# A change to a kernel

A Trainium2 kernel in raw Bass. Each change is traced through the code before it is run; then its result is given, and at the end why.

## The inputs

From the reference program:

~~~python
kernel_name = 'mk_macaron_d1_jaxref_r4_a535d3'
~~~

The reference program's inputs, by name, type and shape:

~~~text
L0_attn_x: float32 [1, 4096, 256]
L0_attn_WQ: float32 [16, 16, 256]
L0_attn_WK: float32 [16, 16, 256]
L0_attn_WV: float32 [16, 16, 256]
L0_attn_WO: float32 [16, 256, 16]
L0_ffn_W_exp: float32 [256, 1024]
L0_ffn_b_exp: float32 [1024]
L0_ffn_up_weights: float32 [10, 512, 2, 2]
L0_ffn_up_bias: float32 [1024]
L0_ffn_down_weights: float32 [10, 512, 2, 2]
L0_ffn_W_con: float32 [1024, 256]
L0_ffn_b_con: float32 [256]
L0_ffn_down_bias: float32 [256]
~~~

## The kernel

This version passes the check below. Parts that the changes do not touch are left out, as marked.

~~~python
import concourse.bass as bass
from concourse import mybir
from contextlib import ExitStack
f32 = mybir.dt.float32
f32r = mybir.dt.float32r
i32 = mybir.dt.int32
bf16 = mybir.dt.bfloat16
ALU = mybir.AluOpType
ACT = mybir.ActivationFunctionType
AX = mybir.AxisListType
S, D, H, DH = 4096, 256, 16, 16
HID, STAGES = 1024, 10
P = 128
TILE = 512
NT = S // TILE
NB = S // P
BT = TILE // P
DK = D // P
HB = HID // P
INNER = 7
DV = DH + 1
PARTS = 2
# ... lines 23 to 25 left out
SC = GROUPS * DH
# ... lines 27 to 29 left out
ORDER = [5, 4, 3, 2, 1, 0, 6, 7]
# ... lines 31 to 33 left out
LAST = {j: max(n for n, (a, _) in enumerate(CH) if a == j) for j in range(NT)}
# ... lines 35 to 37 left out
NU = len(UNITS)
UNIT_N = H * NU
GROUP = 3
GROUP_N = UNIT_N // GROUP + 1
VALUES_BEHIND = 3
FINAL_BEHIND = 3
S_BANKS = 3
P_BUFFERS = 8
C_BUFFERS = 6
FOLD_WIDTHS = (256,)
# ... lines 48 to 53 stand in the diff
H_AHEAD = 7
MX0_FIRST = (BT - 1) * BT
LAST_LEFT = len(MX0[NT - 2]) - 4
SLICE = 2 * 16
# ... lines 58 to 65 left out
def place(j):
    return (j + 2) % NT
W_LEN = w_offset(INNER)
MU_ORDER = (0, 2, 1, 3)
# ... lines 70 to 76 stand in the diff
        X = sb("X", [P, NB, D])
        OA = sb("OA", [P, NB, D])
        V = sb("V", [P, NB, H, DV])
        KT = sb("KT", [P, S])
        QT = sb("QT", [P, S])
        PG = sb("PG", [P, HB, TILE])
        PB = [PG[:, i, :] for i in range(P_BUFFERS)]
        VH = sb("VH", [P, NB, DV])
        MU, MUL = sb("MU", [P, DK, HID]), sb("MUL", [P, DK, HID])
        MD = sb("MD", [P, HB, D])
        WQ, WK, WO = (sb(n, [P, DK, D]) for n in ("WQ", "WK", "WO"))
        XN = sb("XN", [P, BT, D])
        XTH, XTL = (sb(n, [P, DK, TILE]) for n in ("XTH", "XTL"))
        X2 = sb("X2", [P, PARTS, DK, TILE])
        X2H, X2L = X2[:, 0, :, :], X2[:, 1, :, :]
        W2 = sb("W2", [P, PARTS, 3, DK, D])
        WH, WL = W2[:, 0, :, :, :], W2[:, 1, :, :, :]
        G = PG
        SP3 = [OA[:, 16 + 4 * i:20 + 4 * i, :].rearrange("p a b -> p (a b)")
               .rearrange("p (k t) -> p k t", k=PARTS) for i in range(4)]
        XN2A = OA[:, 0:BT, :]
        OS3 = sb("OS3", [P, O_BUFFERS, P])
        OS = [OS3[:, i, :] for i in range(O_BUFFERS)]
        MASK = sb("MASK", [P, TILE + 3 * P], bf16)
# ... lines 101 to 107 left out
        OB = sb("OB", [P, D])
        OB2 = OS3[:, 0:D // P, :].rearrange("p a b -> p (a b)")
        BNS = sb("BNS", [P, NB, 6])
        LN = sb("LN", [P, 4, NB])
        MEAN = sb("MEAN", [P, NB])
        RSTD = sb("RSTD", [P, NB])
        MXP = sb("MXP", [P, NB, NT])
        NEGM = sb("NEGM", [P, NB // 2])
        MP = sb("MP", [P, 2, PARTS, NB // 2])
        MT = [sb(f"MT{i}", [P, Q32]) for i in range(2)]
        PS = ctx.enter_context(nc.psum_tensor("PS", [P, 8 * 512], f32))
# ... lines 119 to 122 left out
        def y_bank(b, y=None):
            return bank((4 if y == Y_W0 else 6) + b % 2, D)
# ... lines 125 to 127 left out
            TURNS += h[:H_AHEAD] + ([("qk", (t - 1) * 4 + w) for w in range(4)] if t else []) + h[H_AHEAD:]
        def turn_bank(kind, i):
            return 2 + TURNS.index((kind, i)) % 2
        def before_in_bank(kind, i):
# ... lines 132 to 139 stand in the diff
        g_ = G[:, :, :].rearrange("p a b -> p (a b)")
        def wide(i):
# ... lines 142 to 147 stand in the diff
        FOLD_A = 2 * HB * (D + 1)
        FU, FD = fold_scratch(oa), fold_scratch(vv)
        V_TAIL = NB * H * DV - DK * D
        WV = vv[:, V_TAIL:V_TAIL + DK * D].rearrange("p (k d) -> p k d", k=DK)
        BW = D + 1
        WE = g_[:, 0:HB * BW].rearrange("p (b d) -> p b d", b=HB)
        WC = MD
# ... lines 155 to 157 left out
        AT = oa[:, FOLD_A:FOLD_A + HID]
        def wc_block(b):
            return WC[:, b, :]
        o_parts = nc.dram_tensor("o_parts", [H, Q32, S], f32).ap()
        scratch = {n: nc.dram_tensor(f"{n}_parts", [PARTS, H * DH, S], f32).ap() for n in "qk"}
        const_rdy, dve_seq, pool_seq = sem("const_rdy"), sem("dve_seq"), sem("pool_seq")
        in_up, in_down = ([sem(f"{n}{s}") for s in range(INNER)] for n in ("in_up", "in_down"))
        in_we, in_wc, in_d, in_proj, in_bias = (
            sem(n) for n in ("in_we", "in_wc", "in_d", "in_proj", "in_bias"))
        x_in = [sem(f"x_in{t}") for t in range(NT)]
        a_up, a_down = sem("a_up"), sem("a_down")
        fold_ps, mix_a, mix_v, mu_ps, mu_ev, mu_low, xt_high = (
            sem(n) for n in ("fold_ps", "mix_a", "mix_v", "mu_ps", "mu_ev", "mu_low", "xt_high"))
        at_ps, at_ev, md_ps, md_ev, gb_rdy, ob_rdy = (
            sem(n) for n in ("at_ps", "at_ev", "md_ps", "md_ev", "gb_rdy", "ob_rdy"))
        bns_done, ln_step, var_rdy, std_rdy = sem("bns_done"), sem("ln_step"), sem("var_rdy"), sem("std_rdy")
        xn_rdy, tr_ps, xt_rdy, xb_rdy = sem("xn_rdy"), sem("tr_ps"), sem("xt_rdy"), sem("xb_rdy")
        ot_rdy, x2_half = sem("ot_rdy"), sem("x2_half")
        w_high, w_low, x2_high, x2_rdy = sem("w_high"), sem("w_low"), sem("x2_high"), sem("x2_rdy")
        os_out = [sem(f"os_out{i}") for i in range(O_BUFFERS)]
        ld_o = [sem(f"ld_o{i}") for i in range(2)]
        h_ps, gelu_done, y_ps, y_ev = sem("h_ps"), sem("gelu_done"), sem("y_ps"), sem("y_ev")
        qk_ps, hi_done, parts_done = (
            sem(n) for n in ("qk_ps", "hi_done", "parts_done"))
        parts_out = [sem(f"parts_out{i}") for i in range(4)]
        v_ps, v_ev = sem("v_ps"), sem("v_ev")
        att_init = sem("att_init")
        ld_ck, ld_cq, ld_nk, ld_nq = ([sem(f"ld_{n}{t}") for t in range(NT)] for n in ("ck", "cq", "nk", "nq"))
        m_ld = [sem("m_ld0"), sem("m_ld1")]
        m_ld_n = [sem("m_ld_n0"), sem("m_ld_n1")]
        st_ps, exp_done, masked, pv_done = sem("st_ps"), sem("exp_done"), sem("masked"), sem("pv_done")
        mx_copied, fold_step, mx_folded = sem("mx_copied"), sem("fold_step"), sem("mx_folded")
        vh_rdy = [sem(f"vh_rdy{t}") for t in range(NT)]
# ... lines 191 to 196 stand in the diff
            return 2 * t - 1 if t else 0
        def seq_p(t):
            return 2 * t + 2 if t < NT - 1 else 2 * NT - 1
        def seq_f2(k):
# ... lines 201 to 208 left out
        def mx0_beside(t):
            late = [(t - 2, i) for i in range(MX0_FIRST, len(MX0[t - 2]))] if t >= 2 else []
            soon = [(t - 1, i) for i in range(min(MX0_FIRST, len(MX0[t - 1])))] if 1 <= t < NT else []
            if t == NT - 1:
                soon = soon[:LAST_LEFT]
            if t == NT:
                late = [(NT - 2, i) for i in range(LAST_LEFT, len(MX0[NT - 2]))]
            return [late[i:i + 2] for i in range(0, len(late), 2)], soon
        def pair(late, place):
            k = ("h5", "qk", "h7", "v").index(place)
            return late[k] if k < len(late) else []
        def beside_y(late, soon, t, b):
            left = [item for p in late[3 if t == NT - 1 else 4:] for item in p] if t < NT else []
            return (left[BT:] + soon)[BT * (b - 1):BT * b] if b else left[0:BT]
        x_v = x.rearrange("(t b p) d -> t p b d", p=P, b=BT)
        def tile_blocks(t):
            return slice(t * BT, (t + 1) * BT)
        def block_at(t, b):
            return slice(t * BT + b, t * BT + b + 1)
# ... lines 228 to 241 left out
        def mix_steps(down):
            order = (9, 8, 7) if down else (7, 8, 9)
            wt = DD if down else DU
            for k, s in enumerate(order):
# ... lines 246 to 251 left out
        def mix_src(down, k, b):
            if k == 0:
                return wc_block(b) if down else bank(b, BW)
            w = D if down else BW
            return (T0, T1)[k % 2][:, b, 0:w]
        def mix_dst(down, k, b):
            w = D if down else BW
            return (T1, T0)[k % 2][:, b, 0:w]
        O_SUM = bank(O_BANK, P)
# ... lines 261 to 270 left out
        VALUES_IN, first = [], 0
        for g in range(GROUP_N):
            last = min(GROUP * (g + 1) - VALUES_BEHIND, UNIT_N) if g < GROUP_N - 1 else UNIT_N
            stop = next((u + 1 for u in range(first, last) if ends_tile(u)), last)
            VALUES_IN.append(range(first, stop))
            first = stop
        def tile_ended(n):
            h, n = divmod(n, NCH)
            return [(h, j) for j in range(NT) if 0 <= h < H and LAST[j] == n]
# ... lines 280 to 288 left out
        COPY_N = {u: n for n, u in enumerate(u for u in range(MX_UNITS) if copied(u))}
# ... lines 290 to 294 left out
        def split_items(i):
            h, grp = divmod(i, 2)
            first, last = (LAST[ORDER[FIRST_ROWS - 1]] + 1) * BT if grp else 0, NU if grp else (
                LAST[ORDER[FIRST_ROWS - 1]] + 1) * BT
            return [h * NU + m - MX_AHEAD for m in range(first, last) if h * NU + m >= MX_AHEAD]
        def split_group(i):
            return split_items(i)[-1] // GROUP + 1
        def splits_in(g):
            return [(i, k) for i in range(1, 2 * H) for k in range(4) if split_group(i) + k // GROUP == g]
# ... lines 304 to 319 left out
        def _(sp):
# ... lines 321 to 332 left out
            for b, d in ((b_con, OB[:, :]), (down_b, OB2)):
                sp.dma_start(d, b.rearrange("(o d) -> o d", o=1).to_broadcast([P, D])).then_inc(in_bias, 16)
            for d, w in ((WQ, wq), (WK, wk), (WV, wv), (WO, wo)):
                sp.dma_start(d[:, :, :], w.rearrange("(k p) n -> p k n", p=P)).then_inc(in_proj, 16)
            def load_k(kt, h, c, sig):
                ts, hs = slice(c * TILE, (c + 1) * TILE), slice(h * DH, (h + 1) * DH)
                sp.dma_start(kt[0:2 * DH, ts], scratch["k"][0:2, hs, ts]).then_inc(sig, 16)
                sp.dma_start(kt[2 * DH:3 * DH, ts], scratch["k"][0:1, hs, ts]).then_inc(sig, 16)
            def load_q(qt, h, j, sig):
                ts, hs = slice(j * TILE, (j + 1) * TILE), slice(h * DH, (h + 1) * DH)
                to = slice(place(j) * TILE, (place(j) + 1) * TILE)
                sp.dma_start(qt[0:2 * DH, to], scratch["q"][0:1, hs, ts].to_broadcast([2, DH, TILE])).then_inc(sig, 16)
                sp.dma_start(qt[2 * DH:3 * DH, to], scratch["q"][1:2, hs, ts]).then_inc(sig, 16)
            def load_m(i):
                g = i % 2
                sp.wait_ge(mt_ev, i + 1)
                half = NB // 2
                c0 = (1 - g) * (S // 2)
                for to, sig in ((CQ, m_ld[g]), (NQ, m_ld_n[g])) if i >= 2 * (H - 1) else ((CQ, m_ld[g]),):
# ... lines 352 to 354 left out
            def store_sums(h, j):
                q = h * NT + RANK[j]
                sp.wait_ge(os_ev, q + 1)
                sp.dma_start(o_parts[h, :, j * TILE:(j + 1) * TILE].rearrange("v (b t) -> b v t", b=BT),
                             OS[q % O_BUFFERS][:, :]).then_inc(os_out[q % O_BUFFERS], 16)
            def load_sums(k):
                j = tile_at(k)
                q = (H - 1) * NT + k
# ... lines 363 to 365 left out
                ts = slice(j * TILE, (j + 1) * TILE)
                for i in range(DK):
                    hs = slice(i * P // DH, (i + 1) * P // DH)
                    sp.dma_start(OT[k % 2][:, i, :], o_parts[hs, 0:DH, ts]).then_inc(ld_o[k % 2], 16)
                    sp.dma_start(SUMS[k % 2][:, i, :], o_parts[hs, DH:DV, ts].to_broadcast([P // DH, DH, TILE])
                                 ).then_inc(ld_o[k % 2], 16)
            def store_part(t, w):
                part = PART_AT[w]
                sp.wait_ge(parts_done, t * 4 + w + 1 + FREE_QK)
                dst = scratch["q" if part < 2 else "k"][:, (part % 2) * P:(part % 2 + 1) * P, t * TILE:(t + 1) * TILE]
# ... lines 376 to 395 left out
            for s in range(-AHEAD, H * NCH + 3):
                for i in range(1, 2 * H):
# ... lines 398 to 400 left out
                j, c = CH[n] if h < H - 1 else (0, 1)
# ... lines 402 to 409 left out
                j, c = CH[n] if 0 <= h < H - 1 else (0, 1)
# ... lines 411 to 419 left out
                for h, j in tile_ended(s - 3):
                    if h == H - 1 and RANK[j] < 2:
# ... lines 422 to 430 left out
            for g in range(2):
                sp.wait_ge(m_ld[g], 16 * BT * H)
                sp.wait_ge(m_ld_n[g], 16 * BT)
        @block.gpsimd
        def _(pool):
# ... lines 436 to 444 left out
            nc.gpsimd.affine_select(out=MASK[:, :], in_=MASK[:, :], compare_op=ALU.is_ge, fill=-1e30, base=3 * P,
                                    pattern=[[-1, TILE + 3 * P]], channel_multiplier=1).then_inc(const_rdy, 1)
# ... lines 447 to 452 left out
            inner_product(nc.gpsimd, FD, link, in_down)
            pool.sem_inc(a_down, 1)
            def add_bias(t, n):
                pool.wait_ge(xn_rdy, n + 1)
# ... lines 457 to 464 stand in the diff
                    pool.sem_inc(passed[0], 1)
                nc.gpsimd.tensor_copy(VH[:, c * BT:(c + 1) * BT, :],
                                      V[:, c * BT:(c + 1) * BT, h, :]).then_inc(vh_rdy[c], 1)
# ... lines 468 to 475 left out
            def fold(u):
# ... lines 477 to 480 left out
                for k, w in enumerate(FOLD_WIDTHS):
                    done = steps + 3 * k
                    d = c[:, w:2 * w]
                    nc.gpsimd.tensor_tensor(d, d, c[:, 0:w], ALU.subtract).then_inc(fold_step, 1)
# ... lines 485 to 487 left out
                    last = nc.gpsimd.tensor_tensor(c[:, 0:w], d, c[:, 0:w], ALU.add)
                    if w != FOLD_WIDTHS[-1]:
                        last.then_inc(fold_step, 1)
                        pool.wait_ge(fold_step, done + 3)
                last.then_inc(mx_folded, 1)
            def copies_v_in(g):
                for u in group_units(g - 2) if g >= 2 else ():
                    h, _, j, c, k = unit(u)
                    if j == NT - 1 and k == BT - 1 and h < H - 1:
# ... lines 497 to 503 stand in the diff
                for u in items_in(g):
                    if copied(u):
                        fold(u)
                copies_v_in(g)
            def low_hidden(k):
                for b in range(HB):
                    pool.wait_ge(gelu_done, (k + NT) * HB + b + 1 + FREE_H)
                    nc.gpsimd.tensor_tensor(GL[:, b, :].bitcast(f32r), G[:, b, :], GH[:, b, :], ALU.subtract
                                            ).then_inc(gl_rdy, 1)
# ... lines 513 to 516 left out
        def _(act):
            act.sem_inc(gelu_done, FREE_H)
# ... lines 519 to 524 left out
            def std(k, cols):
                act.wait_ge(var_rdy, k + 1)
                nc.scalar.activation(LN[:, 3, cols], LN[:, 2, cols], ACT.Sqrt).then_inc(std_rdy, 1)
            def mix_a_side(down, stages, blocks=range(HB)):
                for k, b, ia, ib, wa, wb in mix_steps(down):
# ... lines 530 to 535 left out
                    nc.scalar.activation(TT[:, b, 0:D if down else BW], mix_src(down, k, ia), ACT.Copy,
                                         scale=wa).then_inc(mix_a, 1)
            std(0, slice(0, 2 * BT))
            act.wait_ge(in_d, 16)
            mix_a_side(0, (0, 1, 2))
            for n, i in enumerate(MU_ORDER):
# ... lines 542 to 547 stand in the diff
                    act.wait_ge(h_ps, n * HB + b + 1)
                    src = bank(turn_bank("h", n * HB + b) if isinstance(n, int) and n < NT else 2 + b % 4)
                    if n >= NT:
# ... lines 551 to 556 stand in the diff
                for i in range(2):
                    act.wait_ge(at_ps, i + 1)
                    nc.scalar.activation(AT[:, i * 512:(i + 1) * 512], bank(6 + i), ACT.Copy).then_inc(at_ev, 1)
                for i in range(4):
                    act.wait_ge(md_ps, i + 1)
                    nc.scalar.activation(MD[:, 2 * i:2 * i + 2, :].rearrange("p a b -> p (a b)"), bank(5 + i % 3), ACT.Copy,
                                         scale=0.5).then_inc(md_ev, 1)
            def high_weights():
                act.wait_ge(in_proj, 64)
                for i, w in enumerate((WQ, WK, WV)):
                    nc.scalar.activation(WH[:, i, :, :].bitcast(f32r), w[:, :, :], ACT.Copy
                                         ).then_inc(w_high, 1)
            def high_parts(t):
                for w in range(4):
                    act.wait_ge(parts_out[w], t * 16 + 16)
                    act.wait_ge(qk_ps, t * 4 + w + 1)
                    nc.scalar.activation(SP3[w][:, 0, :].bitcast(f32r), bank(turn_bank("qk", t * 4 + w)), ACT.Copy).then_inc(hi_done, 1)
            def take_v(t, blocks=range(BT)):
                for b in blocks:
                    act.wait_ge(v_ps, t * BT + b + 1)
                    nc.scalar.activation(V[:, t * BT + b, :, 0:DH],
                                         y_bank(b).rearrange("p (h v) -> p h v", v=DH), ACT.Copy
                                         ).then_inc(v_ev, 1)
# ... lines 580 to 585 stand in the diff
                    nc.scalar.activation(EXP_FIRST[:, :], ident[:, 0:1], ACT.Exp)
                    act.wait_ge(tr_ps, seq_p(t - 1) + 1)
                    nc.scalar.activation(X2H[:, 1, :].bitcast(f32r), bank(1), ACT.Copy).then_inc(x2_half, 1)
                if t == 0:
# ... lines 590 to 595 left out
                    gelus(0, 0, range(6, H_AHEAD))
                elif t < NT:
                    gelus(t, t, range(H_AHEAD))
                if t:
# ... lines 600 to 610 stand in the diff
                _, _, j, c, k = unit(u)
                q0 = P * k if j == c else 0
                if u >= P_BUFFERS:
                    act.wait_ge(pv_done, u - P_BUFFERS + 1)
                act.wait_ge(st_ps, u + 1)
                nc.scalar.activation(PB[u % P_BUFFERS][:, q0:TILE], bank(s_bank(u))[:, q0:TILE],
                                     ACT.Exp, scale=1.0 / DH ** 0.5).then_inc(exp_done, 1)
            def copy_maxima(u):
# ... lines 619 to 625 left out
                nc.scalar.activation(COPY[n % C_BUFFERS], bank(mx_bank(u)), ACT.Copy).then_inc(mx_copied, 1)
            def take_sums(u):
# ... lines 628 to 632 left out
                nc.scalar.activation(OS[q % O_BUFFERS][:, :], O_SUM, ACT.Copy).then_inc(os_ev, 1)
            for g in range(GROUP_N):
# ... lines 635 to 637 left out
                    if copied(u):
                        copy_maxima(u)
                for u in VALUES_IN[g]:
                    if ends_tile(u):
# ... lines 642 to 651 stand in the diff
            seq = [0]
            def link(ins):
                seq[0] += 1
                ins.then_inc(dve_seq, 1)
# ... lines 656 to 671 left out
            def finish_stats(k, cols, w, done, before_std=None, here=False):
# ... lines 673 to 675 left out
                L = [LN[:, i, 0:w] for i in range(4)]
                me, mo = BNS[:, cols, 1], BNS[:, cols, 4]
                ve, vo = BNS[:, cols, 2], BNS[:, cols, 5]
                dve.wait_ge(bns_done, done)
                nc.vector.tensor_tensor(L[0], me, mo, ALU.add)
                step(nc.vector.tensor_tensor(L[1], me, mo, ALU.subtract), 1)
                nc.vector.tensor_scalar(MEAN[:, cols], L[0], 0.5, None, ALU.mult)
                step(nc.vector.tensor_tensor(L[2], L[1], L[1], ALU.mult), 2)
                step(nc.vector.tensor_tensor(L[0], ve, vo, ALU.add), 3)
                step(nc.vector.tensor_scalar(L[1], L[0], 1.0 / D, EPS, ALU.mult, ALU.add), 4)
# ... lines 686 to 688 left out
                if here:
                    dve.wait_ge(var_rdy, k + 1)
                    r, v = RSTD[:, cols], L[2]
                    link(nc.vector.tensor_scalar(r.bitcast(i32), v.bitcast(i32), 1, None, ALU.logical_shift_right))
                    link(nc.vector.tensor_scalar(r.bitcast(i32), r.bitcast(i32), -1, RSQRT_BITS, ALU.mult, ALU.add))
                    for n in range(3):
                        link(nc.vector.tensor_tensor(L[0], r, r, ALU.mult))
                        link(nc.vector.scalar_tensor_tensor(L[1], L[0], -0.5, v, ALU.mult, ALU.mult))
                        last = nc.vector.scalar_tensor_tensor(r, L[1], 1.5, r, ALU.add, ALU.mult)
                        if n < 2:
                            link(last)
                    step(last, 5)
# ... lines 701 to 703 left out
                step(nc.vector.reciprocal(RSTD[:, cols], L[3]), 5)
            def normalize(dst, t, before):
                if before is not None:
                    dve.wait_ge(tr_ps, before)
                for b in range(BT):
                    last = nc.vector.tensor_scalar(
                        dst[:, b, :], X[:, block_at(t, b), :].rearrange("p o d -> p (o d)"),
                        MEAN[:, block_at(t, b)], RSTD[:, block_at(t, b)], ALU.subtract, ALU.mult)
                last.then_inc(xn_rdy, 1)
            def mix_v_side(down, stages, blocks=range(HB)):
                for i, (k, b, ia, ib, wa, wb) in enumerate(mix_steps(down)):
# ... lines 715 to 719 left out
                    nc.vector.scalar_tensor_tensor(mix_dst(down, k, b), mix_src(down, k, ib), wb,
                                                   TT[:, b, 0:D if down else BW], ALU.mult, ALU.add
                                                   ).then_inc(mix_v, 1)
            def scale_down():
                for k, b, ia, ib, wa, wb in mix_steps(1):
                    if k == 0:
                        nc.vector.tensor_scalar(TT[:, b, 0:D], mix_src(1, 0, ia), wa, None, ALU.mult).then_inc(mix_a, 1)
            def take_transposed_parts(t, seq):
                dve.wait_ge(tr_ps, seq + 1)
                b = tr_bank(seq) * 512
                src = PS[:, b:b + DK * 512].rearrange("p (k t) -> p k t", k=DK)
                nc.vector.tensor_copy(XTH[:, :, :].bitcast(f32r), src).then_inc(xt_high, 1)
                dve.wait_ge(xt_high, t + 1)
                nc.vector.tensor_tensor(XTL[:, :, :].bitcast(f32r), src, XTH[:, :, :], ALU.subtract
                                        ).then_inc(xt_rdy, 1)
            finish_stats(0, slice(0, 2 * BT), 2 * BT, 2 * BT)
# ... lines 736 to 739 left out
            def projected_parts(t):
                dve.wait_ge(tr_ps, seq_p(t) + 1)
                src = PS[:, 0:DK * 512].rearrange("p (k t) -> p k t", k=DK)
                nc.vector.tensor_copy(X2H[:, :, :].bitcast(f32r), src).then_inc(x2_high, 1)
                dve.wait_ge(x2_high, t + 1)
                nc.vector.tensor_tensor(X2L[:, :, :].bitcast(f32r), src, X2H[:, :, :], ALU.subtract
                                        ).then_inc(xt_rdy, 1)
            def projected_parts_last(t):
# ... lines 748 to 750 left out
                nc.vector.tensor_tensor(X2L[:, 0, :].bitcast(f32r), bank(0), X2H[:, 0, :], ALU.subtract
                                        ).then_inc(x2_rdy, 1)
                dve.wait_ge(x2_half, 1)
                nc.vector.tensor_tensor(X2L[:, 1, :].bitcast(f32r), bank(1), X2H[:, 1, :], ALU.subtract
                                        ).then_inc(xt_rdy, 1)
            def low_projections():
                for i, w in enumerate((WQ, WK, WV)):
                    dve.wait_ge(w_high, i + 1)
                    nc.vector.tensor_tensor(WL[:, i, :, :].bitcast(f32r), w[:, :, :], WH[:, i, :, :], ALU.subtract
                                            ).then_inc(w_low, 1)
            def low_weights():
                for n, i in enumerate(MU_ORDER):
                    cols = slice((i % 2) * 512, (i % 2 + 1) * 512)
                    dve.wait_ge(mu_ev, n + 1)
                    nc.vector.tensor_tensor(MUL[:, i // 2, cols].bitcast(f32r), bank(2 + n), MU[:, i // 2, cols],
                                            ALU.subtract).then_inc(mu_low, 1)
            def split_step(g, grp, k):
                i = 2 * g + grp
                nb = NB // 2
# ... lines 770 to 776 left out
                else:
# ... lines 778 to 780 left out
                    elif k == 2:
                        ins = nc.vector.tensor_tensor(mp[1].bitcast(f32r), r, mp[0], ALU.subtract)
# ... lines 783 to 785 left out
            def residual_block(t, y, b, beside=()):
                for item in beside:
                    maximum0(*item)
                dve.wait_ge(y_ps, y * BT + b + 2)
                xb = X[:, block_at(t, b), :].rearrange("p o d -> p (o d)")
                nc.vector.tensor_tensor(xb, y_bank(b, y), xb, ALU.add).then_inc(y_ev, 1)
# ... lines 792 to 795 left out
            def low_parts(t, beside):
                for w in range(4):
                    u = t * 4 + w
                    dve.wait_ge(hi_done, u + 1)
                    nc.vector.tensor_tensor(SP3[w][:, 1, :].bitcast(f32r), bank(turn_bank("qk", u)), SP3[w][:, 0, :],
                                            ALU.subtract).then_inc(parts_done, 1)
                    if w == 1:
                        for item in beside:
                            maximum0(*item)
            def maximum0(j, i):
                n, qs = MX0[j][i]
                maximum(MX0_START[j] + i, n, qs)
            def maximum(seq, n, qs, b=None):
                j, c = CH[n]
                b = 4 + qs % 2 if b is None else b
# ... lines 811 to 821 left out
            for t in range(NT + 1):
                late, soon = mx0_beside(t)
                if t == 0:
                    low_weights()
                    dve.wait_ge(mix_v, 3 * HB)
                    nc.vector.tensor_tensor(GB[:, :], T1[:, :, D], UB, ALU.add).then_inc(gb_rdy, 1)
# ... lines 828 to 834 left out
                else:
                    finish_stats(t + 1, slice((t - 1) * BT, t * BT), BT, NB + t * BT,
                                 here=t < NT)
                    normalize(XN2A, t - 1, seq_p(t - 2) + 1 if t > 1 else None)
                    for item in beside[2:]:
                        maximum0(*item)
# ... lines 841 to 844 left out
                for item in pair(late, "h5") if t < NT else late[0] + late[1]:
                    maximum0(*item)
# ... lines 847 to 853 left out
                if t:
                    low_parts(t - 1, pair(late, "qk") if t < NT else ())
                if t < NT:
                    for item in pair(late, "h7"):
                        maximum0(*item)
# ... lines 859 to 863 left out
                if t < NT:
                    for item in pair(late, "v") if t != NT - 1 else ():
                        maximum0(*item)
                    dve.wait_ge(xb_rdy, t + 1)
                    for b in range(BT):
                        beside = beside_y(late, soon, t, b)
                        residual_block(t, t, b, beside[:2] if b == BT - 1 else beside)
                        if t:
                            dve.wait_ge(y_ev, t * BT + b + 1 + FREE_Y)
                            stats(t, b)
                        if t == 0 and b == 1:
                            finish_stats(1, slice(2 * BT, NB), NB - 2 * BT, NB)
# ... lines 876 to 884 stand in the diff
                _, n, j, c, qs = unit(max_item(u))
                dve.wait_ge(mx_folded, COPY_N[u] + 1)
                nc.vector.tensor_reduce(MXP[:, BT * place(j) + qs, c:c + 1], COPY[COPY_N[u] % C_BUFFERS][:, 0:FOLD_WIDTHS[-1]],
                                        AX.X, ALU.max).then_inc(mx_red, 1)
# ... lines 889 to 898 left out
            def scaled(k):
                dve.wait_ge(ld_o[k % 2], 16 * 2 * DK * (k // 2 + 1))
# ... lines 901 to 903 left out
            def projected(k, y):
                t = tile_at(k)
                for b in range(BT):
                    residual_block(t, y, b)
                residual_stats(t, y)
                finish_stats(k + NT + 2, tile_blocks(t), BT, 2 * NB + k * BT + BT, here=k == 0)
# ... lines 910 to 918 stand in the diff
                scaled(k + 1)
                projected(k + 1, y_w(k + 1))
                normalize(XN, tile_at(k + 1), seq_f2(k) + 1)
                dve.wait_ge(xb_rdy, k + NT + 1)
# ... lines 923 to 930 left out
        def _(pe):
            mm = nc.tensor.matmul
            pe.sem_inc(y_ps, 1)
# ... lines 934 to 936 left out
            for b in range(HB):
                mm(bank(b, BW), AU[:, b * P:(b + 1) * P], WE[:, b, :], start=True, stop=True).then_inc(fold_ps, 1)
            pe.wait_ge(mix_v, HB)
            def transposes(src, src_rdy, n, seq):
# ... lines 941 to 943 left out
                for k in range(DK):
                    for b in range(BT):
                        last = nc.tensor.transpose(bank(tr_bank(seq) + k)[:, b * P:(b + 1) * P],
                                                   src[:, b, k * P:(k + 1) * P], ident[:, :])
                last.then_inc(tr_ps, 1)
            def turn_free(kind, i):
                before = before_in_bank(kind, i)
                if before and before[0] == "h":
                    pe.wait_ge(gelu_done, before[1] + 1 + FREE_H)
                elif before:
                    pe.wait_ge(parts_done, before[1] + 1 + FREE_QK)
            def fold_down():
                pe.wait_ge(a_down, 1)
                for i in range(2):
                    for k in range(4):
                        b = 4 * i + k
                        last = nc.tensor.transpose(PS[:, (6 + i) * 512 + k * P:(6 + i) * 512 + (k + 1) * P],
                                                   AD[:, b * P:(b + 1) * P], ident[:, :])
                    last.then_inc(at_ps, 1)
                pe.wait_ge(at_ev, 2)
                pe.wait_ge(mix_v, 6 * HB)
                for i in range(4):
                    if i == 3:
                        pe.wait_ge(md_ev, 1)
                    for k in range(2):
                        b = 2 * i + k
                        last = mm(bank(5 + i % 3)[:, k * D:(k + 1) * D], AT[:, b * P:(b + 1) * P],
                                  T1[:, b, 0:D], start=True, stop=True)
                    last.then_inc(md_ps, 1)
            def up_block(b, dst, beside=()):
                for k in range(DK):
                    for w, x in ((MU, XTH), (MU, XTL), (MUL, XTH)):
                        last = mm(dst, w[:, k, b * P:(b + 1) * P].bitcast(f32r), x[:, k, :].bitcast(f32r),
                                  start=(k == 0 and x is XTH and w is MU), stop=(k == DK - 1 and w is MUL))
                    if k < DK - 1:
                        for item in beside:
                            maximum0(*item)
                last.then_inc(h_ps, 1)
            def v_blocks(t, behind_v, beside=()):
                pe.wait_ge(xt_rdy, seq_p(t) + 1)
                for b in range(BT):
                    if b == 2:
                        for item in beside:
                            maximum0(*item)
# ... lines 988 to 993 left out
                    cols = slice(b * P, (b + 1) * P)
                    for k in range(DK):
                        high, low = WH[:, 2, k, :], WL[:, 2, k, :]
                        for i, (x, wt) in enumerate(((X2H, high), (X2H, low), (X2L, high))):
                            last = mm(y_bank(b), x[:, k, cols].bitcast(f32r), wt.bitcast(f32r),
                                      start=(k == 0 and i == 0), stop=(k == DK - 1 and i == 2))
                    last.then_inc(v_ps, 1)
            def y_block(b, lhs, rhs, nk, beside=(), y=None):
                for k in range(nk):
                    last = mm(y_bank(b, y), lhs[:, k, b * P:(b + 1) * P], rhs[:, k, :],
                              start=(k == 0), stop=(k == nk - 1))
                    if k % 4 == 3:
# ... lines 1006 to 1011 stand in the diff
                    for loaded in (ld_nk[j], ld_nq[j], ld_ck[j], ld_cq[j]):
                        pe.wait_ge(loaded, SLICE)
                pe.wait_ge(mx_red, seq + 1)
                n, qs = MX0[j][i]
                maximum(seq, n, qs, 4 + qs % 2, QT[:, :], KT[:, :], P)
            def maximum(seq, n, qs, b, q=NQ, k=NK, rows=SC):
                j, c = CH[n]
                w = (qs + 1) * P if j == c else TILE
                mm(bank(b, w), q[0:rows, (BT * place(j) + qs) * P:(BT * place(j) + qs + 1) * P].bitcast(f32r),
                   k[0:rows, c * TILE:c * TILE + w].bitcast(f32r), start=True, stop=True).then_inc(mx_ps, 1)
# ... lines 1022 to 1032 left out
            for n, i in enumerate(MU_ORDER):
                pe.wait_ge(mix_v, 2 * HB + 4 * (i % 2) + 4)
                for k in range(4):
                    last = nc.tensor.transpose(bank(2 + n)[:, k * P:(k + 1) * P],
                                               T1[:, (i % 2) * 4 + k, (i // 2) * P:(i // 2 + 1) * P], ident[:, :])
                last.then_inc(mu_ps, 1)
            for t in range(NT + 1):
                late, soon = mx0_beside(t)
                if t < NT:
                    pe.wait_ge(xt_rdy, seq_f(t) + 1)
                    for b in range(H_AHEAD):
# ... lines 1044 to 1048 left out
                        up_block(b, bank(turn_bank("h", t * HB + b)), pair(late, "h5") if b == H_AHEAD - 1 else ())
                else:
                    transposes(XN2A, xn_rdy, seq_p(t - 1), seq_p(t - 1))
                    for item in late[0] + late[1]:
                        maximum0(*item)
                if t:
                    if t == 1:
                        pe.wait_ge(w_low, 3)
# ... lines 1057 to 1061 left out
                    for w in range(4):
# ... lines 1063 to 1065 left out
                        cols = slice((part % 2) * P, (part % 2 + 1) * P)
                        for k in range(DK):
                            if t == NT and w == 0 and k:
                                pe.wait_ge(xt_rdy, seq_p(t - 1) + 1)
                            high, low = WH[:, part // 2, k, cols], WL[:, part // 2, k, cols]
                            for i, (wt, x) in enumerate(((high, X2H), (high, X2L), (low, X2H))):
                                last = mm(bank(turn_bank("qk", u)), wt.bitcast(f32r), x[:, k, :].bitcast(f32r),
                                          start=(k == 0 and i == 0), stop=(k == DK - 1 and i == 2))
                        last.then_inc(qk_ps, 1)
                        if t < NT and w == 1:
                            for item in pair(late, "qk"):
                                maximum0(*item)
                if t < NT:
                    for b in range(H_AHEAD, HB):
                        turn_free("h", t * HB + b)
                        up_block(b, bank(turn_bank("h", t * HB + b)), pair(late, "h7") if b == HB - 1 else ())
# ... lines 1082 to 1085 left out
                if t and t != NT - 1:
                    v_blocks(t - 1, t == NT, pair(late, "v") if t < NT else ())
                if t < NT:
                    pe.wait_ge(gelu_done, t * HB + HB + FREE_H)
                    if t == 0:
                        pe.wait_ge(md_ev, 4)
                    for b in range(BT):
                        if b < 2 and 0 < t < NT - 1:
                            pe.wait_ge(v_ev, (t - 1) * BT + b + 3 + FREE_V)
                        elif b < 2 and t == NT - 1:
                            pe.wait_ge(v_ev, (t - 1) * BT + FREE_V)
# ... lines 1097 to 1103 stand in the diff
            pe.wait_ge(att_init, 1)
            pe.wait_ge(const_rdy, 2)
            def scores(u):
                h, n, j, c, k = unit(u)
# ... lines 1108 to 1120 left out
                if u == MX_UNITS + S_BANKS:
                    pe.wait_ge(mx_red, H * NMX + FREE_MX)
# ... lines 1123 to 1128 left out
                mm(bank(s_bank(u))[:, q0:TILE], kt[0:SM, kb * P:(kb + 1) * P].bitcast(f32r),
                   qt[0:SM, place(j) * TILE + q0:(place(j) + 1) * TILE].bitcast(f32r),
                   start=True, stop=True).then_inc(st_ps, 1)
            def values(u):
# ... lines 1133 to 1141 left out
                for qs in range(kb if j == c else 0, BT):
                    last = mm(O_SUM[qs * Q32:qs * Q32 + DV, :], VH[:, c * BT + kb, :],
                              PB[u % P_BUFFERS][:, qs * P:(qs + 1) * P],
                              start=(j == c and kb == 0), stop=(c == 0 and kb == (qs if j == c else BT - 1)))
                last.then_inc(pv_done, 1)
            def y_blocks(y, blocks, lhs, rhs, nk):
                for b in blocks:
                    pe.wait_ge(y_ev, y * BT + b + 1)
                    y_block(b, lhs, rhs, nk, y=y)
# ... lines 1151 to 1159 left out
            for g in range(GROUP_N):
# ... lines 1161 to 1167 left out
                last_head = g - (H - 1) * NU // GROUP
                for b in range(BT):
                    if last_head == WO_AT[b]:
                        if b == 0:
                            pe.wait_ge(mx_red, H * NMX + FREE_MX)
                            pe.wait_ge(ot_rdy, 1)
                        y_blocks(Y_W0, (b,), XT2B, WO, DK)
                if last_head == XT_AT:
                    transposes(XN, xn_rdy, 2 * NT, seq_f2(0))
# ... lines 1177 to 1190 stand in the diff
                    pe.wait_ge(gelu_done, (k + NT) * HB + b + 1)
                    up_block(b, bank(2 + b % 4))
            pe.wait_ge(exp_done, UNIT_N)
            pe.wait_ge(os_ev, H * NT)
            for k in range(NT - 1):
                up2(k)
# ... lines 1197 to 1203 stand in the diff
            up2(NT - 1)
            y2_blocks(NT - 1, Y_LAST, range(BT))
def kernel(L0_attn_x, L0_attn_WQ, L0_attn_WK, L0_attn_WV, L0_attn_WO, L0_ffn_W_exp, L0_ffn_b_exp,
           L0_ffn_up_weights, L0_ffn_up_bias, L0_ffn_down_weights, L0_ffn_W_con, L0_ffn_b_con, L0_ffn_down_bias):
# ... lines 1208 to 1218 left out
    def heads_last(w):
        return np.asarray(w).transpose(2, 0, 1).reshape(D, H * DH)
    arrays = {
        "x": np.asarray(L0_attn_x).reshape(S, D),
# ... lines 1223 to 1233 left out
        "wo": np.asarray(L0_attn_WO).transpose(0, 2, 1).reshape(H * DH, D),
# ... lines 1235 to 1238 left out
    out = nc.dram_tensor("out", (S, D), f32, kind="ExternalOutput").ap()
    program(nc, *ins, out)
    r = run_bass_kernel_spmd(nc, [arrays], core_ids=[0])
    return r.results[0]["out"].reshape(1, S, D)
~~~

## The check

Each version is built for the chip and then run in the instruction-level simulator with its race detector on. The run must end, and the outputs must be finite and agree with the reference within bounds. A version can fail by a data race, a semaphore race, a deadlock, NaN or inf, wrong values, a read of memory that it has not written, or a refusal by the build. The simulator fills memory that was never written with NaN and refuses most reads of bytes that still belong to an earlier tile.

## Change 1, to the kernel above

~~~diff
--- before.py
+++ after.py
@@ -48,6 +48,7 @@
 FOLD_STEPS = 3 * len(FOLD_WIDTHS) - 1
 K_FIRST = {c: min(n for n, (_, a) in enumerate(CH) if a == c) for c in range(NT)}
 FIRST_ROWS = 4
+FIRST_V = NB - 2 * BT
 MX0 = [[(CH.index((j, c)), qs) for c in range(j, -1, -1) for qs in range(BT) if CH.index((j, c)) < AHEAD]
        for j in range(NT)]
 MX0_START = [sum(len(m) for m in MX0[:j]) for j in range(NT)]
@@ -70,7 +71,9 @@
 def program(nc, x, w_exp_t, up_w, outer, down_w, w_con, b_con, down_b, wq, wk, wv, wo, out):
     ctx = ExitStack()
     with ctx:
+        AT_BYTE = {}
         def sb(name, shape, dt=f32):
+            AT_BYTE[name] = nc.sbuf_base
             return ctx.enter_context(nc.sbuf_tensor(name, shape, dt))
         def sem(name):
             return ctx.enter_context(nc.semaphore(name))
@@ -132,8 +135,7 @@
             n = TURNS.index((kind, i))
             return TURNS[n - 2] if n >= 2 else None
         GH, GL = (t[:, :].rearrange("p (b t) -> p b t", b=HB) for t in (KT, QT))
-        MDH = W2[:, :, :, :, :].rearrange("p a w k d -> p (a w k d)")[:, 0:HB * D].rearrange("p (b d) -> p b d", b=HB)
-        MDL = X2[:, :, :, :].rearrange("p a k t -> p (a k t)").rearrange("p (b d) -> p b d", b=HB)
+        KEPT = W2[:, :, :, :, :].rearrange("p a w k d -> p (a w k d)")[:, 0:HB // 2 * D]
         CK, CQ, NK, NQ = KT[0:NEXT, :], QT[0:NEXT, :], KT[NEXT:P, :], QT[NEXT:P, :]
         oa = OA[:, :, :].rearrange("p a b -> p (a b)")
         vv = V[:, :, :, :].rearrange("p a b c -> p (a b c)")
@@ -142,6 +144,23 @@
             return oa[:, i * DK * TILE:(i + 1) * DK * TILE].rearrange("p (k t) -> p k t", k=DK)
         COPY = [oa[:, 5 * DK * TILE + i * TILE:5 * DK * TILE + (i + 1) * TILE] for i in range(C_BUFFERS)]
         OT, SUMS, XT2B = [wide(i) for i in range(2)], [wide(2 + i) for i in range(2)], wide(4)
+        def rounded_at(name, home, first, n):
+            return nc.alloc_sbuf_tensor_at(name, [P, n], f32, offset=AT_BYTE[home] + 4 * first)
+        GH0_OA = rounded_at("GH0_OA", "OA", BT * D, (HB - 2) * TILE)
+        GH0_V = rounded_at("GH0_V", "V", FIRST_V * H * DV, 2 * TILE)
+        MDH_V = rounded_at("MDH_V", "V", FIRST_V * H * DV + 2 * TILE, HB // 2 * D)
+        MDH_Q, MDH_K = (rounded_at(f"MDH_{w}", w, 0, DK * D) for w in ("WQ", "WK"))
+        MDL_ALL = rounded_at("MDL", "MD", 0, HB * D)
+        GL0_ALL = rounded_at("GL0", "PG", 0, HB * TILE)
+        def pieces(t, w, n):
+            return [t[:, i * w:(i + 1) * w] for i in range(n)]
+        GH0, GL0 = pieces(GH0_OA, TILE, HB - 2) + pieces(GH0_V, TILE, 2), pieces(GL0_ALL, TILE, HB)
+        MDH_HOMES = [MDH_Q[:, :], MDH_K[:, :]] + pieces(MDH_V, DK * D, 2)
+        MDH0 = [b for t in MDH_HOMES for b in pieces(t, D, 2)]
+        MDH = MDH0[0:HB // 2] + pieces(KEPT, D, HB // 2)
+        MDL = pieces(MDL_ALL, D, HB)
+        GH2, GL2 = ([t[:, b, :] for b in range(HB)] for t in (GH, GL))
+        XTH_ALL = XTH[:, :, :].rearrange("p k t -> p (k t)")
         def fold_scratch(t):
             w, a = t[:, 0:W_LEN], FOLD_A
             return dict(w=w, a=[t[:, a:a + HID], t[:, a + HID:a + 2 * HID]])
@@ -191,6 +210,7 @@
         mx_ps, mx_red, m_step, mt_ev = (sem(n) for n in ("mx_ps", "mx_red", "m_step", "mt_ev"))
         os_ev, out_done = sem("os_ev"), sem("out_done")
         mdh_rdy, mdl_rdy, gl_rdy = sem("mdh_rdy"), sem("mdl_rdy"), sem("gl_rdy")
+        gh_rdy, mdh_kept, mdh_back, ones_rdy = (sem(n) for n in ("gh_rdy", "mdh_kept", "mdh_back", "ones_rdy"))
         passed = [sem(f"passed_{e}") for e in ("pool", "dve", "pe", "sp")]
         FREE_Y, FREE_H, FREE_QK, FREE_V, FREE_MX = 2, 4, 4, 2, 2
         def seq_f(t):
@@ -457,8 +477,23 @@
                 nc.gpsimd.tensor_tensor(X[:, tile_blocks(t), :], X[:, tile_blocks(t), :],
                                         OB[:, :].unsqueeze(1).to_broadcast([P, BT, D]), ALU.add).then_inc(xb_rdy, 1)
             pool.wait_ge(ob_rdy, 1)
+            def low_second():
+                pool.wait_ge(mdh_rdy, len(MDH_HOMES))
+                pool.wait_ge(y_ps, BT + 1)
+                for i, high in enumerate(MDH_HOMES):
+                    nc.gpsimd.tensor_tensor(MDL_ALL[:, i * DK * D:(i + 1) * DK * D].bitcast(f32r),
+                                            MD[:, 2 * i:2 * i + 2, :].rearrange("p a b -> p (a b)"), high, ALU.subtract).then_inc(mdl_rdy, 1)
+            def low_gelu(t):
+                for b in range(HB):
+                    pool.wait_ge(gh_rdy, (t - 1) * HB + b + 1)
+                    nc.gpsimd.tensor_tensor(GL0[b].bitcast(f32r), G[:, b, :], GH0[b], ALU.subtract).then_inc(gl_rdy, 1)
             for t in range(NT):
                 add_bias(t, seq_f(t))
+                if t == 1:
+                    low_second()
+                if t:
+                    low_gelu(t)
+            nc.gpsimd.tensor_copy(XTH_ALL.bitcast(f32r), MDH_V[:, :]).then_inc(mdh_kept, 1)
             def copy_v(h, c):
                 if h:
                     pool.wait_ge(pv_done, (h - 1) * NU + (CH.index((NT - 1, c)) + 1) * BT)
@@ -497,7 +532,11 @@
                         copy_v(h + 1, c)
             pool.wait_ge(v_ev, NT * BT + FREE_V)
             for c in ORDER:
+                if c == FIRST_V // BT:
+                    pool.wait_ge(ones_rdy, 1)
                 copy_v(0, c)
+            pool.wait_ge(mdh_kept, 1)
+            nc.gpsimd.tensor_copy(KEPT.bitcast(f32r), XTH_ALL).then_inc(mdh_back, 1)
             for g in range(GROUP_N):
                 for u in group_units(g):
                     mask(u)
@@ -542,6 +581,15 @@
                 act.wait_ge(mu_ps, n + 1)
                 nc.scalar.activation(MU[:, i // 2, (i % 2) * 512:(i % 2 + 1) * 512].bitcast(f32r), bank(2 + n), ACT.Copy
                                      ).then_inc(mu_ev, 1)
+            def high_gelu(t, b):
+                act.wait_ge(gelu_done, t * HB + b + 1 + FREE_H)
+                nc.scalar.activation(GH0[b].bitcast(f32r), G[:, b, :], ACT.Copy).then_inc(gh_rdy, 1)
+            def high_second():
+                act.wait_ge(w_low, 3)
+                act.wait_ge(md_ev, 4)
+                for i, high in enumerate(MDH_HOMES):
+                    nc.scalar.activation(high.bitcast(f32r), MD[:, 2 * i:2 * i + 2, :].rearrange("p a b -> p (a b)"),
+                                         ACT.Copy).then_inc(mdh_rdy, 1)
             def gelus(n, y, blocks=range(HB)):
                 act.wait_ge(y_ps, y * BT + 1)
                 for b in blocks:
@@ -551,6 +599,8 @@
                         nc.scalar.activation(GH[:, b, :].bitcast(f32r), src, ACT.Gelu, bias=GB[:, b:b + 1])
                     nc.scalar.activation(G[:, b, :], src, ACT.Gelu, bias=GB[:, b:b + 1]
                                          ).then_inc(gelu_done, 1)
+                    if 0 < n < NT and b:
+                        high_gelu(n, b - 1)
             nc.scalar.activation(SQRT_FIRST[:, :], ident[:, 0:1], ACT.Gelu)
             act.wait_ge(gb_rdy, 1)
             def take_md():
@@ -580,6 +630,7 @@
             for t in range(NT + 1):
                 if t == NT:
                     nc.scalar.activation(SQRT_FIRST[:, :], ident[:, 0:1], ACT.Sqrt)
+                    act.wait_ge(mdh_kept, 1)
                     take_v(t - 2, range(BT - 1))
                     std(t + 1, slice(0, BT))
                     take_v(t - 2, range(BT - 1, BT))
@@ -600,11 +651,14 @@
                     high_parts(t - 1)
                 if t < NT:
                     gelus(t, t, range(H_AHEAD, HB))
+                    if t:
+                        high_gelu(t, HB - 1)
                 if t == 0:
                     take_md()
                     high_weights()
                     std(1, slice(0, NB - 2 * BT))
                     nc.scalar.activation(SQRT_FIRST[:, :], ident[:, 0:1], ACT.Gelu)
+                    high_second()
                 if t and t != NT - 1:
                     take_v(t - 1)
             def exponential(u):
@@ -642,10 +696,10 @@
                         take_sums(u)
             for k in range(NT - 1):
                 if k:
-                    act.wait_ge(gl_rdy, k * HB)
+                    act.wait_ge(gl_rdy, (NT - 1 + k) * HB)
                 gelus(k + NT, y_f2(k) - 1)
                 std(k + NT + 3, slice(0, BT))
-            act.wait_ge(gl_rdy, (NT - 1) * HB)
+            act.wait_ge(gl_rdy, 2 * (NT - 1) * HB)
             gelus(2 * NT - 1, Y_LAST)
         @block.vector
         def _(dve):
@@ -876,9 +930,11 @@
                             low_projections()
                             dve.wait_ge(at_ps, 2)
                             dve.wait_ge(w_low, 3)
-                            nc.vector.memset(V[:, :, :, DH:DV], 1.0)
+                            nc.vector.memset(V[:, 0:FIRST_V, :, DH:DV], 1.0)
                     if t == 0:
                         residual_stats(t, t)
+            dve.wait_ge(mdh_kept, 1)
+            nc.vector.memset(V[:, FIRST_V:NB, :, DH:DV], 1.0).then_inc(ones_rdy, 1)
             dve.wait_ge(v_ev, NT * BT + FREE_V)
             nc.vector.memset(O_SUM, 0.0).then_inc(att_init, 1)
             def final_maximum(u):
@@ -910,9 +966,7 @@
             scaled(0)
             projected(0, Y_W0)
             normalize(XN, tile_at(0), None)
-            nc.vector.tensor_copy(MDH.bitcast(f32r), MD[:, :, :]).then_inc(mdh_rdy, 1)
-            dve.wait_ge(mdh_rdy, 1)
-            nc.vector.tensor_tensor(MDL.bitcast(f32r), MD[:, :, :], MDH, ALU.subtract).then_inc(mdl_rdy, 1)
+            dve.wait_ge(mdh_back, 1)
             take_transposed_parts(NT, seq_f2(0))
             for k in range(NT - 1):
                 t = tile_at(k)
@@ -1006,6 +1060,23 @@
                         for item in beside[k // 4 * 2:k // 4 * 2 + 2]:
                             maximum0(*item)
                 last.then_inc(y_ps, 1)
+            def split_y_block(b, y, high, low, first, rest, n, beside=()):
+                products = [(i, w, g) for i in range(HB) for w, g in ((high, first), (low, first))]
+                last_low = [(i, high, rest) for i in range(HB)]
+                if b or y is not None:
+                    products = [p for i in range(HB) for p in (*products[2 * i:2 * i + 2], last_low[i])]
+                else:
+                    products = products + last_low
+                cols = slice(b * P, (b + 1) * P)
+                for m, (i, w, g) in enumerate(products):
+                    if b == 0 and w is high and g is (rest if y is None else first):
+                        pe.wait_ge(gl_rdy, n * HB + i + 1)
+                    last = mm(y_bank(b, y), g[i][:, cols].bitcast(f32r), w[i].bitcast(f32r),
+                              start=m == 0, stop=m == len(products) - 1)
+                    if m % 12 == 11:
+                        for item in beside[m // 12 * 2:m // 12 * 2 + 2]:
+                            maximum0(*item)
+                last.then_inc(y_ps, 1)
             def maximum0(j, i):
                 seq = MX0_START[j] + i
                 if i == 0:
@@ -1097,7 +1168,13 @@
                             pe.wait_ge(y_ev, t * BT + b + 1)
                         else:
                             pe.wait_ge(y_ev, t * BT + b + 1)
-                        y_block(b, G, MD, HB, beside_y(late, soon, t, b))
+                        if t:
+                            if b == 0:
+                                pe.wait_ge(gh_rdy, t * HB)
+                                pe.wait_ge(mdl_rdy, len(MDH_HOMES))
+                            split_y_block(b, None, MDH0, MDL, GH0, GL0, t - 1, beside_y(late, soon, t, b))
+                        else:
+                            y_block(b, G, MD, HB, beside_y(late, soon, t, b))
                 if t == NT - 1:
                     v_blocks(t - 1, False)
             pe.wait_ge(parts_done, 4 * NT + FREE_QK)
@@ -1177,14 +1254,7 @@
             def y2_blocks(k, y, blocks):
                 for b in blocks:
                     pe.wait_ge(y_ev, y * BT + b + 1)
-                    cols = slice(b * P, (b + 1) * P)
-                    for i in range(HB):
-                        if b == 0:
-                            pe.wait_ge(gl_rdy, k * HB + i + 1)
-                        for w, g in ((MDH, GH), (MDL, GH), (MDH, GL)):
-                            last = mm(y_bank(b, y), g[:, i, cols].bitcast(f32r), w[:, i, :].bitcast(f32r),
-                                      start=(i == 0 and w is MDH and g is GH), stop=(i == HB - 1 and g is GL))
-                    last.then_inc(y_ps, 1)
+                    split_y_block(b, y, MDH, MDL, GH2, GL2, k + NT - 1)
             def up2(k):
                 pe.wait_ge(xt_rdy, seq_f2(k) + 1)
                 for b in range(HB):
@@ -1197,7 +1267,7 @@
                 pe.wait_ge(ot_rdy, k + 2)
                 y_blocks(y_w(k + 1), range(BT), XT2B, WO, DK)
                 if k == 0:
-                    pe.wait_ge(mdl_rdy, 1)
+                    pe.wait_ge(mdh_back, 1)
                 y2_blocks(k, y_f2(k), range(BT - 1))
                 transposes(XN, xn_rdy, k + 2 * NT + 1, seq_f2(k + 1))
                 y2_blocks(k, y_f2(k), range(BT - 1, BT))
~~~

### Trace

1. The diff in order.
   - `FIRST_V = NB - 2 * BT` = 24, and `AT_BYTE` records `nc.sbuf_base` per tensor.
   - Old MDH/MDL views of W2/X2 go; `KEPT` is W2 floats 0..1023.
   - `rounded_at` lays GH0 over OA and V, MDH over WQ, WK and V, MDL over MD, GL0 over PG.
   - Four semaphores: gh_rdy, mdh_kept, mdh_back, ones_rdy.
   - Pool: `low_second`, `low_gelu`, a copy to XTH, a copy back to KEPT, a wait on ones_rdy.
   - ACT: `high_gelu`, `high_second`, a wait on mdh_kept, new gl_rdy thresholds.
   - DVE: the V ones memset is cut in two, the MD split is removed, a wait on mdh_back.
   - PE: `split_y_block` for tiles 1..7 and for the second pass.

2. Placement in floats per partition. OA has 8192. XN2A is 0..1023; GH0_OA starts at BT*D = 1024 and takes 6*512 = 3072, to 4095; SP3 starts at block 16 = 4096. These abut exactly. V has 32*272 = 8704. GH0_V is 6528..7551, MDH_V 7552..8575, inside V. The V fold halves end at 4112+2048 = 6160. WV is 8192..8703 and overlaps MDH_V, so WV must be dead first. MDH_Q and MDH_K fill WQ and WK, 512 each. MDL is 2048 on MD, GL0 4096 on PG. Each printed size preceding a recorded home (for example V's 34816 bytes) is a multiple of 32, so padding does not displace the recorded bases. No new SBUF is taken.

3. Does `high_second` overwrite live weights? It waits `w_low` 3, set after DVE read WQ, WK, WV and after DVE's waits on all w_high, so ACT's own reads have completed. `md_ev` 4 means MD is written and the md matmuls are past T1 and AT. Closed by those two waits.

4. MDL in place over MD. Tile 0 still runs `y_block(b, G, MD, HB...)`. y_ps starts at 1, so `pool.wait_ge(y_ps, BT + 1)` = 5 means all four tile 0 blocks are finished. `mdh_rdy` 4 covers ACT's four reads. PE waits `mdl_rdy` 4 before tile 1. Each of four subtractions covers 512 floats with matching high home. The removed DVE reader of MD was the only late one printed.

5. Counting gh_rdy. Tile 1: `gelus(1,1,range(7))` emits high 0..5, the second call emits 6, then `high_gelu(t, 7)`: 8 increments. Pool waits (t-1)*8+b+1: 1..8 for t=1, 49..56 for t=7. PE waits t*8. `0 < n < NT` excludes tile 0 and the second pass. `high_gelu` waits gelu_done t*8+b+1+4, matching FREE_H.

6. GL0 in place over G. Pool writes block b after gh_rdy, so ACT has read it. PE waits gl_rdy (t-1)*8+i+1 in b=0. Next tile's gelu writes G after y_ps (t+1)*4+1, which is every block of tile t. The same wait protects GH0. Ordered.

7. Does PE wait before each GL0 read? For b=0, y None, products are 16 high-G terms then 8 of `rest`; the test `g is rest` with `w is high` fires on all eight. Later blocks follow on the same engine. With y given, the test is `g is first`, firing at each i before its GL2 read; low_hidden's gl_rdy also implies GH is written. n = k+7 gives 56+8k+i+1, and pool has issued 56 in the first pass. ACT's thresholds are (7+k)*8 and 112, the former ones plus 56. Agreed.

8. Could the new waits lock up with the maxima? There are 24 products; m=11 and m=23 place items 0:2 and 2:4, as k=3 and 7 did. m=11 precedes the gl_rdy waits. DVE runs those maxima before waiting on y_ps, except the last block's second pair, which it runs in the next turn, unchanged. Pool's `add_bias(t+1)` now follows `low_gelu(t)`, which needs only tile t's GELUs; DVE needs xb_rdy t+2 one turn later. No cycle appears in the printed lines.

9. V blocks 24..31 under take_v. Turn 6 writes tile 5, blocks 20..23. Tile 6 is skipped at t=7 and written at t=8 after `act.wait_ge(mdh_kept, 1)`. Its v_ps comes from PE after tile 7's y blocks, and the Trainium skill's TensorE page says matmuls complete in program order, so GH0_V and MDH_V are no longer read. Pool's reads precede mdh_kept on its queue; GH0_V reads by Pool are covered by gl_rdy and PE.

10. The copy to XTH. Before it Pool has passed gh_rdy 56, hence tile 7's last GELU, hence its last up_block, the last XTH/XTL reader; DVE's read of XTH precedes xt_rdy. At t=8 the printed path uses X2. The next XTH writer, `take_transposed_parts(NT, ...)`, is behind `mdh_back`. Whether unprinted aliases use XTH, WQ or WK during attention is not printed.

11. KEPT is WH for Q and K. Pool writes it after v_ev 32+2. v_blocks(7) follows the tile 7 q/k products on PE, so WH is dead. `mdh_kept` wait orders XTH's write against Pool's read, as the skill demands across Q7 cores. MD blocks 4..7 sit in MDH_V, and MDH is MDH0[0:4] plus KEPT, so indices agree. PE waits mdh_back.

12. Ones. DVE's late memset of V[24:32], column 16, follows tile 7's residual blocks (PE done) and mdh_kept (Pool done). ACT's take_v may run at the same time on columns 0..15: disjoint bytes, interleaved. Pool copies c=6 then 7 last in ORDER, and waits ones_rdy at c=6; blocks 0..23 got ones at t=0. A byte-accurate detector reports nothing.

13. Operand rules. Every matmul input of the split is written through `.bitcast(f32r)`: GH0, GL0, MDH, MDL, KEPT by way of XTH. Separate tensor names keep plain V, MD and PG writes apart. Pool touches SBUF only. The high/low product set is the one the second pass used, so accuracy should hold.

14. The riskiest new access is take_v into V block 24 onwards over MDH_V; it closes with `act.wait_ge(mdh_kept, 1)` and PE order. Remaining doubt is the interleaved memset and unprinted aliases. No fault follows from the printed lines; a pass is expected.

Verdict before the run: it passes the check (chance of passing: 80 in 100).

### Result

The version passed the check. It also gave the right result on a Trainium2 chip.

## Why change 1 passed

A near version failed with a data race:

~~~text
RaceCondition: Single-core race (core 0)
READ(KT) without proper synchronization with prior op WRITE(KT) which is Activation instruction #2804, but this READ is only synchronized with Activation instructions through #2803.
Prior Instruction I-13630 : ACT Activation wait:S[h_ps]>=69 out=[dt.float32r@KT_set+2048:[[4096, 128], [1, 512]]] in=[dt.float32@PS_set+1024:[[4096, 128], [1, 512]], dt.float32@GB_set+4:[[8, 128], [1, 1]], 1, 0] func=ActivationFunctionType.Gelu 
[cut]
~~~

From that version to this one:

~~~diff
--- before.py
+++ after.py
@@ -1070,5 +1070,5 @@
                 cols = slice(b * P, (b + 1) * P)
                 for m, (i, w, g) in enumerate(products):
-                    if b == 0 and g is rest:
+                    if b == 0 and w is high and g is (rest if y is None else first):
                         pe.wait_ge(gl_rdy, n * HB + i + 1)
                     last = mm(y_bank(b, y), g[i][:, cols].bitcast(f32r), w[i].bitcast(f32r),
~~~

The easiest place to break is the second pass of `split_y_block`. With `y` given, each block `i` runs three products: high with GH2, low with GH2, high with GL2. ACT writes GH in `gelus` without an increment of its own; only the following G activation raises `gelu_done`. `low_hidden` waits for that count and then raises `gl_rdy`. So `pe.wait_ge(gl_rdy, n * HB + i + 1)` before the first GH2 read of block `i` covers the GH write. The passing line does this: `g is (rest if y is None else first)`. The replaced loop did it too, waiting at the top of each `i` when `b == 0`.

The near version tested `g is rest`, so block `i` waited only before its GL2 product, after both GH2 reads. The message fits `k` = 0, `b` = 4. `h_ps` 69 is 8*8+4+1, PSUM offset 1024 is bank 2, KT offset 2048 is 4*512, and the GB offset is 4. PE had waits only through block 3, matching "only synchronized with Activation instructions through #2803", likely block 3's G activation, with #2804 the GH write of block 4. The deciding rule comes from code and message: a read by another engine needs a wait that covers its writer.

For `y is None` both conditions select the same eight products.

The trace in hindsight. The forecast was right. Step 7 decided it: the wait fires on `first` at each `i` before the GL2 read, and `gl_rdy` implies that GH is written. Step 14 ranks `take_v` as the riskiest access, while the near run broke in step 7's place. Step 11 is false in "as the skill demands across Q7 cores": the GPSIMD page asks for a wait where a different core wrote the partitions, and both copies start at partition 0, so each core rereads its own. The recounts hold: V ranges 6528..7551 and 7552..8575, `gh_rdy` 1..8 and 49..56, `gl_rdy` 112. Step 10 left unprinted aliases open, and step 14 the memset beside `take_v`. The simulator accepted both, and the chip run gave the right result.

To carry over. When a loop's products are reordered or its wait is moved under a condition, check for each product order that the wait stands before the first read of every buffer it covered, including one whose writer has no increment of its own.
